# A change to a kernel

A Trainium2 kernel in raw Bass. Each change is traced through the code before it is run; then its result is given, and at the end why.

## The inputs

From the reference program:

~~~python
kernel_name = 'mk_gnn_ffn_d4_gnn_r32_e10b88'
~~~

The reference program's inputs, by name, type and shape:

~~~text
x: float32 [3125, 256]
src: int32 [53125]
dst: int32 [53125]
edge_attr_8: float32 [53125, 8]
edge_weight: float32 [53125]
L0_gnn_W: float32 [4, 256, 64]
L0_gnn_a_src: float32 [4, 64, 1]
L0_gnn_a_dst: float32 [4, 64, 1]
L0_ffn_router_w: float32 [8, 256]
L0_ffn_w1: float32 [8, 256, 256]
L0_ffn_b1: float32 [8, 256]
L0_ffn_w2: float32 [8, 256, 256]
L0_ffn_b2: float32 [8, 256]
L1_gnn_W_rel: float32 [256, 256]
L1_gnn_b_rel: float32 [256]
L1_gnn_W_root: float32 [256, 256]
L1_gnn_gamma: float32 [256]
L1_gnn_beta: float32 [256]
L1_ffn_W1: float32 [256, 1024]
L1_ffn_b1: float32 [1024]
L1_ffn_Wg: float32 [1024, 8]
L1_ffn_bg: float32 [8]
L1_ffn_Wd: float32 [8, 1024, 256]
L1_ffn_bd: float32 [8, 256]
L2_gnn_W1: float32 [256, 256]
L2_gnn_as1: float32 [256]
L2_gnn_ad1: float32 [256]
L2_gnn_b1: float32 [256]
L2_gnn_W2: float32 [256, 256]
L2_gnn_as2: float32 [256]
L2_gnn_ad2: float32 [256]
L2_gnn_b2: float32 [256]
L2_gnn_W3: float32 [256, 256]
L2_gnn_as3: float32 [256]
L2_gnn_ad3: float32 [256]
L2_gnn_b3: float32 [256]
L2_ffn_Wr: float32 [256, 8]
L2_ffn_br: float32 [8]
L2_ffn_ln_g: float32 [8, 256]
L2_ffn_ln_b: float32 [8, 256]
L2_ffn_W1: float32 [8, 256, 1024]
L2_ffn_b1: float32 [8, 1024]
L2_ffn_W2: float32 [8, 1024, 256]
L2_ffn_b2: float32 [8, 256]
L3_gnn_c1_w1: float32 [256, 256]
L3_gnn_c1_b1: float32 [256]
L3_gnn_c1_w2: float32 [256, 256]
L3_gnn_c1_b2: float32 [256]
L3_gnn_c1_g: float32 [256]
L3_gnn_c1_b: float32 [256]
L3_gnn_bn1_g: float32 [256]
L3_gnn_bn1_b: float32 [256]
L3_gnn_c2_w1: float32 [256, 256]
L3_gnn_c2_b1: float32 [256]
L3_gnn_c2_w2: float32 [256, 256]
L3_gnn_c2_b2: float32 [256]
L3_gnn_c2_g: float32 [256]
L3_gnn_c2_b: float32 [256]
L3_gnn_bn2_g: float32 [256]
L3_gnn_bn2_b: float32 [256]
L3_ffn_Wr: float32 [256, 8]
L3_ffn_br: float32 [8]
L3_ffn_W1: float32 [8, 256, 512]
L3_ffn_b1: float32 [8, 512]
L3_ffn_W2: float32 [8, 512, 256]
L3_ffn_b2: float32 [8, 256]
L3_ffn_gamma: float32 [256]
L3_ffn_beta: float32 [256]
~~~

## The kernel

This version passes the check below. Parts that the changes do not touch are left out, as marked.

~~~python
from contextlib import ExitStack
import concourse.bass as bass
from concourse import mybir
F32 = mybir.dt.float32
BF16 = mybir.dt.bfloat16
I32 = mybir.dt.int32
I16 = mybir.dt.int16
U16 = mybir.dt.uint16
ALU = mybir.AluOpType
ACT = mybir.ActivationFunctionType
AX_X = mybir.AxisListType.X
RMAX = bass.bass_isa.ReduceOp.max
PE, DVE, ACTIVATION = mybir.EngineType.PE, mybir.EngineType.DVE, mybir.EngineType.Activation
N, E, C = 3125, 53125, 256
P = 125
T = N // P
CH = E // P
KH = C // 128
GT = 5
NG = T // GT
GN = GT * P
PARTS = ((0, 3), (3, 2))
BLK = 20
TB = 5
GD = TB * BLK
GROUPS = -(-N // GD)
# ... lines 27 to 34 left out
BIG = 1.0e30
SPAN = 448
SPANS = tuple((a, min(a + SPAN, N)) for a in range(0, N, SPAN))
# ... lines 38 to 42 left out
class Phase:
    count = 0
# ... lines 45 to 58 left out
    def sb(self, name, shape, dt=F32):
        return self.stack.enter_context(self.nc.sbuf_tensor(self.tag + name, shape, dt))
    def psum(self, name, shape, dt=F32):
        return self.stack.enter_context(self.nc.psum_tensor(self.tag + name, shape, dt))
    def sem(self, name):
        self.sems.append(self.nc.alloc_semaphore(self.tag + name))
        return self.sems[-1]
    def block(self):
        return self.stack.enter_context(self.nc.Block())
class Steps:
    def __init__(self, eng, sem, base=0):
        self.eng, self.sem, self.base, self.n = eng, sem, base, 0
    def __call__(self, ins):
        self.n += 1
        ins.then_inc(self.sem, 1)
        self.eng.wait_ge(self.sem, self.base + self.n)
def tile(t):
    return bass.ds(t, 1)
def nodes(t, n=1):
    return bass.ds(t * P, n * P)
def rows(ap):
    return ap.rearrange("(t p) c -> p t c", p=P)
class Graph:
    def __init__(self, nc, stack):
        def sb(name, shape, dt=F32):
            return stack.enter_context(nc.sbuf_tensor(name, shape, dt))
# ... lines 85 to 87 left out
        self.weight = sb("edge_weight_col", [P, CH + PAD])
        self.iota = sb("node_number", [P, N + WIN], I16)
        self.ident = sb("identity", [128, 128])
        self.zeros = sb("zeros", [P, C + 2 * HEADS])
        self.ones = sb("ones", [128, P])
# ... lines 93 to 97 left out
        before = nc.s_assert_within(values[TB], 0, CH * BLOCKS)
# ... lines 99 to 112 left out
        count = eng.value_load(self.windows[0:1, 1, tile(r)], min_val=1, max_val=most)
        before = eng.value_load(self.windows[0:1, 2, tile(r)], min_val=0, max_val=most * ROUNDS)
# ... lines 115 to 136 left out
        ends = ph.sb("ends", [P, 2, CH])
# ... lines 138 to 142 left out
        both = ph.sb("both", [1, 2, 2, BLOCKS // 2])
        q = ph.sb("q", [1, 5, BLOCKS])
        qi = ph.sb("qi", [1, BLOCKS], I32)
        before = ph.sb("before", [1, BLOCKS], I32)
        round_ends = ph.sb("round_ends", [1, 2, ROUNDS])
        turned = ph.psum("turned", [1, 2, 2, 256])
        cleared = ph.sem("cleared")
# ... lines 150 to 153 left out
        step = ph.sem("step")
        ends_ready = ph.sem("ends_ready")
        joined = ph.sem("joined")
        reached = ph.sem("reached")
# ... lines 158 to 276 left out
    then(dve.scalar_tensor_tensor(out=var[:], in0=diff[:], scalar=0.25, in1=var[:], op0=ALU.mult, op1=ALU.add))
# ... lines 278 to 282 left out
def normalize(nc, g, X, XT, XN=None, unit_rows=False, twice=False, table=None):
# ... lines 284 to 294 left out
        turned = ph.psum("turned", [128, GT, 512])
        stat = ph.sem("stat")
        step = ph.sem("step")
# ... lines 298 to 302 left out
        stored = ph.sem("stored")
# ... lines 304 to 375 left out
def project(nc, g, XT, weight, out, bias=None, relu=False, table=None, fold=(), att=None):
# ... lines 377 to 381 left out
        vec = ph.sb("vec", [128, max(len(fold), 1), width])
        prod = ph.sb("prod", [128, width])
        b_all = ph.sb("b_all", [P, width])
        slot = ph.sb("slot", [128, GT, KH, P])
        acc = ph.psum("acc", [P, GT, 512])
        loaded = ph.sem("loaded")
        folded = ph.sem("folded")
# ... lines 389 to 392 left out
        stored = ph.sem("stored")
# ... lines 394 to 420 left out
            def feed(i, k):
                dve.tensor_copy(slot[:, k], XT[:, :, nodes(i * GT + k)]).then_inc(slot_ready, 1)
# ... lines 423 to 472 left out
def aggregate(nc, g, weights, M, AT):
    with Phase(nc) as ph:
        heavy = ph.sb("heavy", [ROWS, 4, T, GD])
        acc = ph.psum("acc", [128, 2, KH, 512])
# ... lines 477 to 485 left out
        def _(sp):
            def one(r, i, m):
                sp.wait_ge(added, r * KH + KH)
                for n in range(2):
                    slot = 2 * m + n
                    sp.dma_start(heavy[:, slot].rearrange("p h d -> p (h d)"), weights[bass.ds((r * 2 + n) * ROWS, ROWS), :]).then_inc(loaded[slot], 16)
# ... lines 492 to 496 left out
            def one(r, i, m):
                for n in range(2):
                    pe.wait_ge(loaded[2 * m + n], i * 16 + 16)
                for h in range(KH):
                    pe.wait_ge(kept, r * KH + h + 1)
                    for t in range(T):
                        last = pe.matmul(acc[:, m, h, 0:2 * GD], M[:, t, h * 128:(h + 1) * 128], heavy[0:P, 2 * m:2 * m + 2, t],
                                         start=(t == 0), stop=(t == T - 1))
                    last.then_inc(added, 1)
            over_pairs(pe, one)
        @block.scalar
        def _(act):
            def one(r, i, m):
                for h in range(KH):
                    act.wait_ge(added, (r + 2) * KH + h + 1)
                    act.activation(AT[:, h, bass.ds(r * (2 * GD), 2 * GD)], acc[:, m, h, 0:2 * GD], ACT.Copy).then_inc(kept, 1)
# ... lines 513 to 519 stand in the diff
        hi_i = ph.sb("hi_i", [P, CH + PAD], I32)
        hi = ph.sb("hi", [P, CH + PAD])
        lo = ph.sb("lo", [P, CH + PAD])
# ... lines 523 to 528 left out
        low = ph.sb("low", [P, 2, LEAD, P], BF16)
        low_more = ph.sb("low_more", [P, 2, P], BF16)
        heavy = ph.sb("heavy", [P, 2, PARTS_OF, LEAD, P], BF16)
        heavy_more = ph.sb("heavy_more", [P, 2, PARTS_OF, P], BF16)
        cell = ph.sb("cell", [P, 2, LEAD, BLK * T], BF16)
# ... lines 534 to 540 stand in the diff
        setup = ph.sem("setup")
        ready = ph.sem("ready")
        low_ready = ph.sem("low_ready")
# ... lines 544 to 547 left out
        block_kept = ph.sem("block_kept")
        flip_ready = ph.sem("flip_ready")
        flip_kept = ph.sem("flip_kept")
# ... lines 551 to 565 stand in the diff
            then(dve.tensor_copy(hi_i[:], scaled[:]))
            then(dve.tensor_scalar(hi_i[:], hi_i[:], 19, None, ALU.arith_shift_right))
            then(dve.tensor_copy(hi[:], hi_i[:]))
# ... lines 569 to 579 left out
            dve.sem_inc(block_kept, 2)
            dve.sem_inc(flip_kept, 4)
            def cells(out, b, c):
                dve.tensor_scalar(out, g.iota[:, 0:BLK * T], base[:, tile(b)], key[:, chunk_at(nc, c)], ALU.add, ALU.is_equal).then_inc(ready, 1)
            with dve.Fori(0, GROUPS) as j:
                for s, (first, rounds, before) in enumerate(g.blocks_of(nc, DVE, j)):
# ... lines 586 to 588 left out
                    dve.tensor_tensor(low[:, mine].rearrange("p a k n -> p (a k) n"), g.iota[:, 0:P].unsqueeze(1).to_broadcast([P, LEAD, P]),
                                      lo[:, chunk_at(nc, first, LEAD)].unsqueeze(2).to_broadcast([P, LEAD, P]), ALU.is_equal).then_inc(low_ready, 1)
# ... lines 591 to 605 left out
        def _(pe):
# ... lines 607 to 612 left out
            def loops(at, block_of):
                first = block_of * BLK
                for t in sorted({first // P, (first + BLK - 1) // P}):
                    lo, hi = max(first, t * P), min(first + BLK, t * P + P, LOOPED)
# ... lines 617 to 645 left out
            def turns(j):
                pe.wait_ge(block_kept, (j + 1) * TB + 2)
                for f, (a, e) in enumerate(FLIPS):
                    pe.wait_ge(flip_kept, j * len(FLIPS) + f + 1)
# ... lines 650 to 652 left out
            def step(j, looped=None):
# ... lines 654 to 662 left out
            for j in range(looped - 1):
                step(j, j + 1)
            with pe.Fori(looped - 1, GROUPS - 1) as j:
                step(j)
# ... lines 667 to 675 stand in the diff
                    for out, h in ((turned, 0), (sums[0:P, m], 1)):
                        last = act.activation(out[:, :, s * BLK:s * BLK + BLK].rearrange("p h d -> p d h"),
                                              acc[:, turn_of(nc, b), h, 0:BLK * T].rearrange("p a (d h) -> p (a d) h", h=T), ACT.Copy)
                    last.then_inc(block_kept, 1)
            def lays(j):
# ... lines 681 to 687 stand in the diff
                keeps(i * 2 + 1, i, 1)
                lays(i * 2 + 1)
# ... lines 690 to 694 left out
        def _(sp):
            sp.sem_inc(stored, 16)
            for m in range(2):
                sp.sem_inc(sums_stored[m], 16)
            with sp.Fori(0, GROUPS // 2) as i:
                for m in range(2):
                    j = i * 2 + m
# ... lines 702 to 711 stand in the diff
PIECES = ((0, 5), (5, 4), (9, 4), (13, 4))
def attend_edges(nc, g, table, a_dst, dst_flat, dst_row, X):
    W = C + HEADS
# ... lines 715 to 717 left out
    with Phase(nc) as ph:
# ... lines 719 to 726 left out
        index = ph.sb("index", [128, SETS, R_CH], I32)
# ... lines 728 to 730 left out
        spread = ph.sb("spread", [P, R_CH, P])
# ... lines 732 to 734 left out
        peak = ph.sb("peak", [P, SETS])
        minus = ph.sb("minus", [P, SETS])
        peak_of = ph.sb("peak_of", [P, T])
        factor = ph.sb("factor", [P, SETS, T])
        total = ph.sb("total", [P, T, W])
        den = ph.sb("den", [P, T, HEADS])
        acc = ph.psum("acc", [P, 2, 512])
# ... lines 742 to 748 left out
        step = ph.sem("step")
# ... lines 750 to 759 left out
        turned = ph.sem("turned")
# ... lines 761 to 763 left out
        raised = ph.sem("raised")
# ... lines 765 to 791 left out
            def one(r, m):
                pool.wait_ge(index_ready, r + 1)
                ended = pool.value_load(g.tiles[0:1, tile(r - 2), 2:3].rearrange("p r k -> p (r k)"), min_val=1, max_val=T * ROUNDS)
                for s, (lo, n) in enumerate(PIECES):
                    pool.wait_ge(spread_used, ended * NP + s + 1)
                    pool.nop(nofuse=True)
                    rows_of(r, m, lo, n)
# ... lines 799 to 812 left out
            def one(r, i, m):
                sp.wait_ge(ends_done, r + 1)
                sp.dma_start(dst_all[:, m], dst_row[bass.ds(r * GE, GE)].partition_broadcast(128)).then_inc(dst_loaded[m], 16)
# ... lines 816 to 834 left out
            def exponents(r, m):
                act.wait_ge(logit_ready, r + 1)
                act.activation(message[0:P, m, :, C:W], logit[:], ACT.Exp, bias=minus[:, m:m + 1]).then_inc(raised, 1)
            def one(r, i, m, coming):
                if coming > 0:
                    exponents(r + 1, (m + 1) % SETS)
                act.wait_ge(group_added, r + 1)
                act.activation(factor[:, m], peak_of[:], ACT.Exp, bias=minus[:, m:m + 1]).then_inc(factor_ready, 1)
                if coming >= SETS:
                    act.wait_ge(landed[m], (i + 1) * (16 * R_CH))
                    act.nop(nofuse=True)
                    indices(r + SETS, m)
                    ends_of(r + SETS, m, i + 1)
# ... lines 848 to 881 left out
            def spreads(r, t, v):
                for s, (lo, n) in enumerate(PIECES):
                    dve.wait_ge(spread_used, v * NP + s + 1)
                    dve.tensor_tensor(spread[:, lo:lo + n], g.iota[:, nodes(t)].unsqueeze(1).to_broadcast([P, n, P]),
                                      g.dstf[:, bass.ds(r * R_CH + lo, n)].unsqueeze(2).to_broadcast([P, n, P]),
                                      ALU.is_equal).then_inc(spread_ready, 1)
# ... lines 888 to 911 left out
            def one(r, i, m, coming):
                if coming > 0:
                    logits(r + 1, i + (m + 1) // SETS, (m + 1) % SETS, 0)
                    scales(r + 1, (m + 1) % SETS)
                (first, count, before), (first_next, _, _) = g.tiles_of(nc, DVE, r, 2)
                with dve.Fori(0, count) as q:
                    t = tile_at(nc, first, q)
                    v = before + q
                    after, t_after = visit_after(nc, r, q, first, count, first_next)
                    spreads(after, t_after, v + 1)
                    dve.wait_ge(factor_ready, r + 2)
                    dve.wait_ge(spread_used, v * NP + 2 * NP)
                    dve.tensor_tensor(peak_of[:, tile(t)], peak_of[:, tile(t)], peak[:, m:m + 1], ALU.max).then_inc(visit_added, 1)
                    o = total[:, tile(t), :].rearrange("p a c -> p (a c)")
                    dve.scalar_tensor_tensor(out=o, in0=o, scalar=factor[:, m, tile(t)], in1=acc[:, turn_of(nc, v), 0:W].rearrange("p a c -> p (a c)"),
                                             op0=ALU.mult, op1=ALU.add).then_inc(visit_added, 1)
                    dve.wait_ge(visit_added, v * 2 + 5)
                dve.sem_inc(group_added, 1)
# ... lines 930 to 967 left out
            def one(r, i, m, coming):
                if coming > 1:
                    terms(r + 2, (m + 2) % SETS, g.tiles_of(nc, PE, r + 2)[0])
                if coming > 0:
                    peaks(r + 1)
                (first, count, before), = g.tiles_of(nc, PE, r)
                with pe.Fori(0, count) as q:
                    v = before + q
                    at = acc[:, turn_of(nc, v), 0:W].rearrange("p a c -> p (a c)")
                    pe.wait_ge(visit_added, v * 2 + 1)
                    for s, (lo, n) in enumerate(PIECES):
                        pe.wait_ge(spread_ready, v * NP + s + 1)
                        pe.wait_ge(scaled, r * NP + s + 1)
                        for k in range(lo, lo + n):
                            last = pe.matmul(at, spread[:, k], message[0:P, m, k], start=(k == 0), stop=(k == R_CH - 1))
                        last.then_inc(spread_used, 1)
# ... lines 984 to 1002 left out
def route(nc, g, logits, picks, weight, guard=None):
    K = len(picks)
# ... lines 1005 to 1009 left out
        peak = ph.sb("peak", [P, T])
        key = ph.sb("key", [P, T])
        counted = ph.sem("counted")
        step = ph.sem("step")
        shifted = ph.sem("shifted")
        raised = ph.sem("raised")
# ... lines 1016 to 1049 left out
def place(nc, g, picks, owner, dest, plan):
    K = len(picks)
    KT = K * T
    MORE = N // UN
    UM = units_most(K)
    with Phase(nc) as ph:
        both = ph.sb("both", [P, T, NX])
# ... lines 1057 to 1064 left out
        shift = ph.sb("shift", [P, 1])
        row = ph.sb("row", [P, KT])
        begin_i = ph.sb("begin_i", [P, UM + 1], I32)
        begin = ph.sb("begin", [P, UM + 1])
# ... lines 1069 to 1080 left out
        taken = ph.sb("taken", [128, UM])
        whole = ph.sb("whole", [128, UM])
# ... lines 1083 to 1085 left out
        acc = ph.psum("acc", [P, 2, 512])
# ... lines 1087 to 1090 left out
        step = ph.sem("step")
# ... lines 1092 to 1193 left out
def split_rows(eng, out, in_, sem):
    eng.dma_start(out[0:WIDE], in_[0:WIDE]).then_inc(sem, 16)
    eng.dma_start(out[WIDE:P], in_[WIDE:P]).then_inc(sem, 16)
def collect_rows(nc, made, weight, K, X, keep=None):
# ... lines 1198 to 1205 left out
            def one(i, m):
                sp.wait_ge(used, i * (GT * K) + GT * K)
                for k in range(K):
                    split_rows(sp, got[:, m, k], made[bass.ds(wasted(K) + k * N + i * GN, GN), :].rearrange("(t p) c -> p t c", p=P), loaded[m])
# ... lines 1210 to 1243 left out
        turned = ph.psum("turned", [128, 512])
# ... lines 1245 to 1248 left out
        cleared = ph.sem("cleared")
# ... lines 1250 to 1374 left out
            def feed(v, first=False):
                dve.wait_ge(got_ready, v + unused + 1)
                if not first:
                    dve.wait_ge(unit_turned, v)
                dve.nop(nofuse=True)
                dve.tensor_copy(rows_in[:], got[0:P, slot_at(v, unused)].rearrange("p a c -> p (a c)")).then_inc(rows_ready, 1)
# ... lines 1381 to 1409 left out
def sparse_experts(nc, g, logits, XN, X, table, made, K, guard=None, keep=False, **weights):
    with ExitStack() as st:
        weight = st.enter_context(nc.sbuf_tensor(f"weight{Phase.count}", [P, T, K], F32))
        plan = st.enter_context(nc.sbuf_tensor(f"plan{Phase.count}", [P, 3, NX], I32))
# ... lines 1414 to 1420 left out
        collect_rows(nc, made, weight, K, X, keep=XN if keep else None)
def experts(nc, g, XT, share, out, w1, b1, w2, hidden, gain=None, offset=None, pairs=4, choose=None):
# ... lines 1423 to 1536 left out
        acc = ph.psum("acc", [128, 4, 512])
# ... lines 1538 to 1569 left out
def norm_over_nodes(nc, g, F, gamma, beta, relu, add=None):
# ... lines 1571 to 1574 left out
        minus = ph.sb("minus", [128, KH])
        var = ph.sb("var", [128, KH])
        root = ph.sb("root", [128, KH])
        scale = ph.sb("scale", [128, KH])
        shift = ph.sb("shift", [128, KH])
        tmp = ph.sb("tmp", [128, KH])
        loaded = ph.sem("loaded")
        step = ph.sem("step")
# ... lines 1583 to 1631 left out
        turned = ph.psum("turned", [P, GT, 512])
# ... lines 1633 to 1660 left out
def hidden_logits(nc, g, XT, w1, b1, wg, bg, logits):
    hidden = w1.shape[-1]
    HC = hidden // 128
    with Phase(nc) as ph:
# ... lines 1665 to 1678 left out
        turned = ph.sem("turned")
# ... lines 1680 to 1689 left out
        def _(pe):
            pe.wait_ge(loaded, 64)
            with pe.Fori(0, NG) as i:
# ... lines 1693 to 1705 left out
                for m, (first, count) in enumerate(PARTS):
# ... lines 1707 to 1711 left out
                    last.then_inc(turned, 1)
        @block.scalar
        def _(act):
            act.wait_ge(loaded, 64)
            with act.Fori(0, NG) as i:
                for m, (first, count) in enumerate(PARTS):
                    act.wait_ge(gate_done, i * 2)
                    for c in range(HC):
                        act.wait_ge(up_done, i * UP + m * HC + c + 1)
                        act.activation(hid[:, m, c, 0:count * P], up[:, c % 4, 0:count * P], ACT.Gelu,
                                       bias=b1s[:, c:c + 1]).then_inc(hid_ready, 1)
        @block.vector
        def _(dve):
            dve.wait_ge(loaded, 64)
            with dve.Fori(0, NG) as i:
                for m, (first, count) in enumerate(PARTS):
                    dve.wait_ge(gate_done, i * 2 + m + 1)
                    dve.wait_ge(turned, i * 2)
                    dve.tensor_scalar(gate_row[:, m, 0:count * P], gate[:, m, 0:count * P], bgs[:, 0:1], None, ALU.add).then_inc(row_ready, 1)
                for m, (first, count) in enumerate(PARTS):
# ... lines 1732 to 1933 stand in the diff
            pe.wait_ge(folded, FOLDS)
            for b, (lo, hi) in enumerate(SPANS):
# ... lines 1936 to 1966 stand in the diff
        slot = ph.sb("slot", [P, GT, C])
        raised = ph.sem("raised")
# ... lines 1969 to 1972 left out
        def _(act):
            with act.Fori(0, NG) as i:
                for k in range(GT):
                    act.wait_ge(slot_turned, i * GT + k + 1)
                    act.activation(slot[:, k], R[:, tile(i * GT + k), :].rearrange("p a c -> p (a c)"), ACT.Gelu).then_inc(raised, 1)
        if XT is not None:
            @block.tensor
            def _(pe):
                pe.sem_inc(slot_turned, GT)
                with pe.Fori(0, NG) as i:
                    for k in range(GT):
                        pe.wait_ge(raised, i * GT + k + 1)
# ... lines 1985 to 2006 left out
def route_whole(nc, g, XT, weight, bias, number, share):
    with Phase(nc) as ph:
# ... lines 2009 to 2019 left out
        peak = ph.sb("peak", [1, 1])
# ... lines 2021 to 2024 left out
        acc = ph.psum("acc", [P, 512])
        loaded = ph.sem("loaded")
        counted = ph.sem("counted")
        step = ph.sem("step")
# ... lines 2029 to 2031 left out
        raised = ph.sem("raised")
        top_ready = ph.sem("top_ready")
        spread = ph.sem("spread")
# ... lines 2035 to 2091 left out
        step = ph.sem("step")
# ... lines 2093 to 2113 left out
        minus = ph.sb("minus", [P, T])
# ... lines 2115 to 2118 left out
        step = ph.sem("step")
# ... lines 2120 to 2126 left out
        stored = ph.sem("stored")
# ... lines 2128 to 2220 left out
def build(nc, arrays, begin=0, end=8):
    d = {name: nc.dram_tensor("in_" + name, a.shape, mybir.dt.from_np(a.dtype), kind="ExternalInput").ap()
         for name, a in arrays.items()}
    result = nc.dram_tensor("out", (N, C), F32, kind="ExternalOutput").ap()
    edge_table = nc.dram_tensor("edge_table", (N, C + HEADS), F32, kind="Internal").ap()
# ... lines 2226 to 2232 stand in the diff
        XT = top.enter_context(nc.sbuf_tensor("XT", [128, KH, N], F32))
        g = Graph(nc, top)
        load_graph(nc, g, d["src"], d["dst"], d["edge_weight"], d["x"], X)
        if begin <= 0 < end:
            normalize(nc, g, X, XT)
            with ExitStack() as st:
                a_dst = st.enter_context(nc.sbuf_tensor("a_dst", [P, T, HEADS], F32))
                with ExitStack() as s2:
                    H = s2.enter_context(nc.sbuf_tensor("H", [P, T, C + 2 * HEADS], F32))
# ... lines 2242 to 2248 stand in the diff
                logits = st.enter_context(nc.sbuf_tensor("logits0", [P, T, NX], F32))
                normalize(nc, g, X, XT, XN, table=table)
                project(nc, g, XT, d["L0_ffn_router"], logits)
# ... lines 2252 to 2264 left out
        if begin <= 3 < end:
            with ExitStack() as st:
# ... lines 2267 to 2271 left out
                sparse_experts(nc, g, logits, XN, X, table, made, K=1, hidden=4 * C, w1=w1.unsqueeze(0), b1=b1.unsqueeze(1), w2=wd, b2=bd)
        if begin <= 4 < end:
            normalize(nc, g, X, XT, unit_rows=True)
# ... lines 2275 to 2281 stand in the diff
                        gelu_rows(nc, g, R, X=X)
        if begin <= 5 < end:
# ... lines 2284 to 2290 left out
        if begin <= 6 < end:
            with ExitStack() as st:
# ... lines 2293 to 2295 left out
                for n in "12":
                    c = "L3_gnn_c" + n
                    with ExitStack() as s2:
                        H = s2.enter_context(nc.sbuf_tensor("H3" + n, [P, T, C], F32))
# ... lines 2300 to 2324 left out
~~~

## The check

Each version is built for the chip and then run in the instruction-level simulator with its race detector on. The run must end, and the outputs must be finite and agree with the reference within bounds. A version can fail by a data race, a semaphore race, a deadlock, NaN or inf, wrong values, a read of memory that it has not written, or a refusal by the build. The simulator fills memory that was never written with NaN and refuses most reads of bytes that still belong to an earlier tile.

## Change 1, to the kernel above

~~~diff
--- before.py
+++ after.py
@@ -513,7 +513,7 @@
             over_pairs(act, one)
 FLIPS = tuple((a, min(a + 4, T)) for a in range(0, T, 4))
 ROWS = 128
-def count_edges(nc, g, counts, weights):
+def count_edges(nc, g, absent, turned_counts, weights):
     with Phase(nc) as ph:
         srcf = ph.sb("srcf", [P, CH + PAD])
         scaled = ph.sb("scaled", [P, CH + PAD])
@@ -534,7 +534,9 @@
         cell_more = ph.sb("cell_more", [P, 2, BLK * T], BF16)
         turned = ph.sb("turned", [P, T, GD])
         sums = ph.sb("sums", [ROWS, 2, T, GD])
-        total = ph.sb("total", [GD, N], U16)
+        total = ph.sb("total", [GD, N], BF16)
+        big = ph.sb("big", [GD, 1])
+        whole = ph.sb("whole", [128, T, GD], U16)
         acc = ph.psum("acc", [P, 2, 2, 512])
         flip = ph.psum("flip", [GD, 4, 512])
         based = ph.sem("based")
@@ -551,15 +553,26 @@
         cleared = ph.sem("cleared")
         stored = ph.sem("stored")
         sums_stored = [ph.sem(f"sums_stored{m}") for m in range(2)]
+        whole_ready = ph.sem("whole_ready")
+        whole_stored = ph.sem("whole_stored")
         block = ph.block()
         SETUP = 9 + 2 * PARTS_OF - 1
         @block.gpsimd
         def _(pool):
             pool.iota(base_i[:], pattern=[[BLK * T, BLOCKS]], base=0, channel_multiplier=0).then_inc(based, 1)
+            pool.memset(whole[:], 0.0).then_inc(whole_ready, 1)
+            pool.sem_inc(whole_stored, 16)
+            pool.wait_ge(whole_ready, 1)
+            with pool.Fori(0, GROUPS) as j:
+                pool.wait_ge(block_kept, j * TB + (TB + 2))
+                pool.wait_ge(whole_stored, j * 16 + 16)
+                pool.nop(nofuse=True)
+                pool.tensor_copy(whole[0:P], turned[:]).then_inc(whole_ready, 1)
         @block.vector
         def _(dve):
             then = Steps(dve, setup)
             dve.memset(sums[:], 0.0).then_inc(cleared, 1)
+            dve.memset(big[:], BIG).then_inc(cleared, 1)
             then(dve.tensor_copy(ident16[:], g.ident[0:P, 0:P]))
             then(dve.tensor_copy(srcf[:], g.src[0:P]))
             then(dve.tensor_scalar(scaled[:], srcf[:], 4195.0, None, ALU.mult))
@@ -667,9 +680,10 @@
             turns(GROUPS - 1)
         @block.scalar
         def _(act):
-            act.wait_ge(cleared, 1)
+            act.wait_ge(cleared, 2)
             def keeps(j, i, m):
                 act.wait_ge(sums_stored[m], i * 16 + 16)
+                act.wait_ge(whole_ready, j + 1)
                 for s in range(TB):
                     b = j * TB + s
                     act.wait_ge(block_used, b + 3)
@@ -681,7 +695,7 @@
                 act.wait_ge(stored, j * 16 + 16)
                 for f, (a, e) in enumerate(FLIPS):
                     act.wait_ge(flip_ready, j * len(FLIPS) + f + 1)
-                    act.activation(total[:, a * P:e * P], flip[:, f % 4, 0:(e - a) * P], ACT.Copy).then_inc(flip_kept, 1)
+                    act.activation(total[:, a * P:e * P], flip[:, f % 4, 0:(e - a) * P], ACT.Relu, scale=-BIG, bias=big[:, 0:1]).then_inc(flip_kept, 1)
             keeps(0, 0, 0)
             with act.Fori(0, GROUPS // 2 - 1) as i:
                 lays(i * 2)
@@ -702,10 +716,14 @@
                     sp.wait_ge(block_kept, j * TB + (TB + 2))
                     sp.dma_start(weights[bass.ds(j * ROWS, ROWS), :], sums[:, m].rearrange("p h d -> p (h d)")).then_inc(sums_stored[m], 16)
                     sp.wait_ge(flip_kept, (j + 1) * len(FLIPS) + 4)
-                    sp.dma_start(counts[bass.ds(j * GD, GD), :], total[:]).then_inc(stored, 16)
+                    sp.dma_start(absent[bass.ds(j * GD, GD), :], total[:]).then_inc(stored, 16)
+                    sp.wait_ge(whole_ready, j + 2)
+                    sp.nop(nofuse=True)
+                    sp.dma_start(turned_counts[:, bass.ds(j * GD, GD)].rearrange("(h n) d -> n h d", n=128), whole[:]).then_inc(whole_stored, 16)
             for m in range(2):
                 sp.wait_ge(sums_stored[m], 8 * GROUPS + 16)
             sp.wait_ge(stored, 16 * GROUPS + 16)
+            sp.wait_ge(whole_stored, 16 * GROUPS + 16)
 PARTS_OF = 3
 FROM = 3
 SETS = 3
@@ -1732,202 +1750,207 @@
                     dve.wait_ge(turned, i * 2 + m + 1)
                     dve.tensor_copy(logits[:, bass.ds(i * GT + first, count), :],
                                     back[:, m, 0:count * NX].rearrange("p (t e) -> p t e", e=NX)).then_inc(kept, 1)
-def attend_nodes(nc, g, counts, XT, weight, a_src, a_dst, bias, out):
-    W = 6
+SLOTS_E = 5
+PASSES = (3, 7, 11, 15, 18)
+def attend_nodes(nc, g, absent, turned_counts, XT, weight, a_src, a_dst, bias, out):
+    UNITS = NG * T
     with Phase(nc) as ph:
-        e_room = ph.sb("e_room", [128, 2, N])
-        e = e_room[0:P]
+        e = ph.sb("e", [128, SLOTS_E, GN])
+        room_e = e[:].rearrange("p k n -> p (k n)")
         taken = [0]
         def room(n):
             taken[0] += n
-            return e_room[:, 1, taken[0] - n:taken[0]]
-        w = room(KH * (C + 1)).rearrange("p (h n) -> p h n", h=KH)
+            return room_e[:, taken[0] - n:taken[0]]
+        w = room(KH * (C + 2)).rearrange("p (h n) -> p h n", h=KH)
         vec = room(2 * C).rearrange("p (a n) -> p a n", a=2)
         prod = room(C)
         col = room(KH)
         wide = room(KH * P).rearrange("p (h n) -> p h n", h=KH)
-        x_tile = room(GT * KH * P).rearrange("p (k h n) -> p k h n", k=GT, h=KH)
-        H = ph.sb("H", [P, T, C + 1])
+        x_tile = ph.sb("x_tile", [128, GT, KH, P])
+        diag = x_tile[0:P]
+        H = ph.sb("H", [P, T, C + 2])
         S = ph.sb("S", [P, N])
-        count = ph.sb("count", [P, 3, N], U16)
-        pen = ph.sb("pen", [P, N], BF16)
-        e_low = ph.sb("e_low", [P, N])
-        eT = ph.sb("eT", [P, 4, 4, P])
-        peak = ph.sb("peak", [P, 2])
-        low = ph.sb("low", [P, T])
-        minus = ph.sb("minus", [P, 2])
-        den = ph.sb("den", [P, 2])
+        pen = ph.sb("pen", [P, 2, N], BF16)
+        reached = ph.sb("reached", [P, N], BF16)
+        count = ph.sb("count", [128, SLOTS_E, GN], U16)
+        shift = ph.sb("shift", [P, 2, 2, GN])
+        s_col = ph.sb("s_col", [P, T])
+        s_low = ph.sb("s_low", [P, T])
+        d_col = ph.sb("d_col", [P, T])
+        peak = ph.sb("peak", [P, T])
+        both = ph.sb("both", [P, GT, 2])
+        den = ph.sb("den", [P, GT])
         b_all = ph.sb("b_all", [P, C])
-        turned = ph.psum("turned", [P, 4, 512])
-        acc = ph.psum("acc", [P, 2, 512])
-        count_ready = [ph.sem(f"count_ready{k}") for k in range(3)]
-        count_free = ph.sem("count_free")
+        acc = ph.psum("acc", [P, GT, 512])
+        spread = ph.psum("spread", [P, 3, 512])
         loaded = ph.sem("loaded")
+        pen_loaded = [ph.sem(f"pen_loaded{k}") for k in range(2)]
+        count_loaded = [ph.sem(f"count_loaded{k}") for k in range(SLOTS_E)]
+        step = ph.sem("step")
         folded = ph.sem("folded")
         s_done = ph.sem("s_done")
         s_kept = ph.sem("s_kept")
         x_tile_ready = ph.sem("x_tile_ready")
         projected = ph.sem("projected")
         h_kept = ph.sem("h_kept")
-        pen_made = ph.sem("pen_made")
+        columns_ready = ph.sem("columns_ready")
         masked = ph.sem("masked")
-        minus_step = ph.sem("minus_step")
+        diag_ready = ph.sem("diag_ready")
+        shift_done = ph.sem("shift_done")
+        shift_kept = ph.sem("shift_kept")
         low_ready = ph.sem("low_ready")
-        e_low_ready = ph.sem("e_low_ready")
         leaky_ready = ph.sem("leaky_ready")
         raised = ph.sem("raised")
         weighed = ph.sem("weighed")
-        run_turned = ph.sem("run_turned")
-        run_kept = ph.sem("run_kept")
-        run_used = ph.sem("run_used")
-        den_ready = ph.sem("den_ready")
+        unit_used = ph.sem("unit_used")
         acc_free = ph.sem("acc_free")
         block = ph.block()
-        RUNS = -(-T // 4)
         FOLDS = 5 * KH
-        banks = [turned[:, b] for b in range(4)] + [acc[:, 0]]
-        def over_tiles(eng, one, begin=0):
-            with eng.Fori(begin, T // W) as i:
-                for k in range(W):
-                    one(i * W + k, i, k)
-            one(T - 1, T // W, 0)
         @block.sync
         def _(sp):
             sp.dma_start(w[:, :, 0:C], weight.rearrange("(h p) n -> p h n", p=128)).then_inc(loaded, 16)
             sp.dma_start(vec[:, 0], a_src.partition_broadcast(128)).then_inc(loaded, 16)
             sp.dma_start(vec[:, 1], a_dst.partition_broadcast(128)).then_inc(loaded, 16)
             sp.dma_start(b_all[:], bias.partition_broadcast(P)).then_inc(loaded, 16)
-            def one(t, i, k):
-                sp.wait_ge(count_free, t + 1)
-                sp.dma_start(count[:, k % 3], counts[nodes(t), :]).then_inc(count_ready[k % 3], 16)
-            over_tiles(sp, one)
+            def tile_pen(t):
+                if t < T:
+                    if t >= 2:
+                        sp.wait_ge(masked, t - 1)
+                    split_rows(sp, pen[:, t % 2], absent[nodes(t), :], pen_loaded[t % 2])
+            def unit_count(v):
+                if v < UNITS:
+                    if v >= SLOTS_E:
+                        sp.wait_ge(weighed, v - SLOTS_E + 1)
+                    q, a = divmod(v, T)
+                    sp.dma_start(count[:, v % SLOTS_E], turned_counts[a * 128:(a + 1) * 128, q * GN:(q + 1) * GN]).then_inc(count_loaded[v % SLOTS_E], 16)
+            tile_pen(0)
+            tile_pen(1)
+            for v in range(SLOTS_E):
+                unit_count(v)
+            for t in range(GT):
+                tile_pen(t + 2)
+            for q in range(NG):
+                for u in range(T):
+                    unit_count(q * T + u + SLOTS_E)
+                    if u in PASSES:
+                        tile_pen((q + 1) * GT + PASSES.index(u) + 2)
         @block.vector
         def _(dve):
-            dve.sem_inc(count_free, 3)
-            dve.sem_inc(acc_free, 2)
-            then = Steps(dve, folded)
+            then = Steps(dve, step)
+            fold = Steps(dve, folded)
             dve.wait_ge(loaded, 64)
             for h in range(KH):
-                then(dve.tensor_tensor(prod, w[:, h, 0:C], vec[:, 0], ALU.mult))
-                then(dve.tensor_reduce(col[:, h:h + 1], prod, AX_X, ALU.add))
-                then(dve.tensor_scalar(wide[:, h], g.ones[:], col[:, h:h + 1], None, ALU.mult))
-                then(dve.tensor_tensor(prod, w[:, h, 0:C], vec[:, 1], ALU.mult))
-                then(dve.tensor_reduce(w[:, h, C:C + 1], prod, AX_X, ALU.add))
-            def feed(begin, end):
-                with dve.Fori(begin, end) as i:
-                    for k in range(GT):
-                        dve.wait_ge(projected, i * GT + k + 1)
-                        dve.tensor_copy(x_tile[:, k], XT[:, :, nodes(i * GT + k)]).then_inc(x_tile_ready, 1)
-            def lows(begin, end, count):
-                dve.wait_ge(h_kept, GT + end)
-                dve.tensor_scalar(low[:, begin:end], H[:, begin:end, C], 0.2, None, ALU.mult).then_inc(low_ready, 1)
-                dve.wait_ge(low_ready, count)
-            def d_of(t):
-                return H[:, tile(t), C:C + 1].rearrange("p a c -> p (a c)")
-            def mask(t, i, k, before=None):
-                s = k % 2
-                dve.wait_ge(count_ready[k % 3], (i * 2 + k // 3 + 1) * 16)
-                dve.tensor_scalar(pen[:], count[:, k % 3], 0.0, -BIG, ALU.is_equal, ALU.mult).then_inc(pen_made, 1)
-                dve.wait_ge(pen_made, t + 1)
-                if before is not None:
-                    dve.wait_ge(run_turned, before * RUNS)
+                fold(dve.tensor_tensor(prod, w[:, h, 0:C], vec[:, 0], ALU.mult))
+                fold(dve.tensor_reduce(w[:, h, C:C + 1], prod, AX_X, ALU.add))
+                fold(dve.tensor_scalar(wide[:, h], g.ones[:], w[:, h, C:C + 1], None, ALU.mult))
+                fold(dve.tensor_tensor(prod, w[:, h, 0:C], vec[:, 1], ALU.mult))
+                fold(dve.tensor_reduce(w[:, h, C + 1:C + 2], prod, AX_X, ALU.add))
+            def feed(i):
+                for k in range(GT):
+                    dve.wait_ge(projected, i * GT + k + 1)
+                    dve.tensor_copy(x_tile[:, k], XT[:, :, (i * GT + k) * P:(i * GT + k + 1) * P]).then_inc(x_tile_ready, 1)
+            def highest(t):
+                dve.wait_ge(pen_loaded[t % 2], (t // 2 + 1) * 32)
+                dve.wait_ge(masked, t)
                 dve.nop(nofuse=True)
-                dve.tensor_tensor_reduce(out=e[:, s], in0=S[:], in1=pen[:], scale=1.0, scalar=0.0, op0=ALU.add,
-                                         op1=ALU.max, accum_out=peak[:, s:s + 1]).then_inc(masked, 1)
-                dve.wait_ge(masked, t + 1)
-                then = Steps(dve, minus_step, t * 3)
-                then(dve.tensor_scalar(peak[:, s:s + 1], peak[:, s:s + 1], d_of(t), None, ALU.add))
-                then(dve.scalar_tensor_tensor(out=peak[:, s:s + 1], in0=peak[:, s:s + 1], scalar=0.2, in1=peak[:, s:s + 1],
-                                              op0=ALU.mult, op1=ALU.max))
-                then(dve.tensor_scalar(minus[:, s:s + 1], peak[:, s:s + 1], -1.0, None, ALU.mult))
-            def leaky(t, k):
-                dve.wait_ge(e_low_ready, t + 1)
-                dve.scalar_tensor_tensor(out=e[:, k % 2], in0=e[:, k % 2], scalar=d_of(t), in1=e_low[:], op0=ALU.add, op1=ALU.max).then_inc(leaky_ready, 1)
-            def one(t, i, k, begins=True, masks=True, ends=True):
-                s = k % 2
-                if begins:
-                    leaky(t, k)
-                if masks:
-                    mask(t + 1, i, k + 1, before=t)
-                dve.wait_ge(raised, t + 1)
-                dve.tensor_tensor_reduce(out=e[:, s], in0=e[:, s], in1=count[:, k % 3], scale=1.0, scalar=0.0, op0=ALU.mult,
-                                         op1=ALU.add, accum_out=den[:, s:s + 1]).then_inc(weighed, 1)
-                dve.wait_ge(weighed, t + 1)
-                dve.tensor_scalar(den[:, s:s + 1], den[:, s:s + 1], 1e-16, None, ALU.add).then_inc(count_free, 1)
-                dve.wait_ge(count_free, t + 4)
-                dve.reciprocal(den[:, s:s + 1], den[:, s:s + 1]).then_inc(den_ready, 1)
-                if ends:
-                    end(t - 1, k - 1, through=t)
-            def end(t, k, through):
-                s = k % 2
-                dve.wait_ge(den_ready, through)
-                dve.wait_ge(run_used, through * RUNS)
-                dve.scalar_tensor_tensor(out=out[:, tile(t), :].rearrange("p a c -> p (a c)"), in0=acc[:, s, 0:C], scalar=den[:, s:s + 1],
-                                         in1=b_all[:], op0=ALU.mult, op1=ALU.add).then_inc(acc_free, 1)
-            feed(0, 2)
-            dve.wait_ge(s_kept, len(SPANS))
-            lows(0, GT, 1)
-            mask(0, 0, 0)
-            feed(2, NG - 1)
-            leaky(0, 0)
-            feed(NG - 1, NG)
-            lows(GT, T, 2)
-            for k in range(W):
-                one(k, 0, k, begins=k > 0, ends=k > 0)
-            with dve.Fori(1, T // W) as i:
-                for k in range(W):
-                    one(i * W + k, i, k)
-            one(T - 1, T // W, 0, masks=False)
-            end(T - 1, 0, through=T)
+                dve.tensor_tensor_reduce(out=reached[:], in0=S[:], in1=pen[:, t % 2], scale=1.0, scalar=0.0, op0=ALU.subtract,
+                                         op1=ALU.max, accum_out=peak[:, t:t + 1]).then_inc(masked, 1)
+            def shifts(q):
+                p, d = peak[:, q * GT:(q + 1) * GT], d_col[:, q * GT:(q + 1) * GT]
+                dve.wait_ge(masked, (q + 1) * GT)
+                then(dve.tensor_tensor(p, p, d, ALU.add))
+                then(dve.scalar_tensor_tensor(out=p, in0=p, scalar=0.2, in1=p, op0=ALU.mult, op1=ALU.max))
+                then(dve.tensor_tensor(both[:, :, 0], d, p, ALU.subtract))
+                then(dve.scalar_tensor_tensor(out=both[:, :, 1], in0=d, scalar=0.2, in1=p, op0=ALU.mult, op1=ALU.subtract))
+                if q:
+                    dve.wait_ge(shift_done, q)
+                dve.nop(nofuse=True)
+                dve.tensor_tensor(diag.rearrange("p k h n -> p (k h) n"), g.ident[0:P, 0:P].unsqueeze(1).to_broadcast([P, 2 * GT, P]),
+                                  both[:].rearrange("p k a -> p (k a)").unsqueeze(2).to_broadcast([P, 2 * GT, P]), ALU.mult).then_inc(diag_ready, 1)
+            def leaky(q, u):
+                v = q * T + u
+                dve.wait_ge(low_ready, v + 1)
+                o = e[0:P, v % SLOTS_E]
+                dve.scalar_tensor_tensor(out=o, in0=shift[:, q % 2, 0], scalar=s_col[:, u:u + 1], in1=o, op0=ALU.add, op1=ALU.max).then_inc(leaky_ready, 1)
+            def weigh(q, u):
+                v = q * T + u
+                k = v % SLOTS_E
+                dve.wait_ge(raised, v + 1)
+                dve.wait_ge(count_loaded[k], (v // SLOTS_E + 1) * 16)
+                dve.nop(nofuse=True)
+                dve.scalar_tensor_tensor(out=e[0:P, k], in0=e[0:P, k], scalar=3.0, in1=count[0:P, k], op0=ALU.min, op1=ALU.mult).then_inc(weighed, 1)
+            def end(q):
+                dve.wait_ge(unit_used, (q + 1) * T)
+                then(dve.tensor_scalar(den[:], acc[:, :, C:C + 1].rearrange("p k a -> p (k a)"), 1e-16, None, ALU.add))
+                then(dve.reciprocal(den[:], den[:]))
+                for k in range(GT):
+                    dve.scalar_tensor_tensor(out=out[:, q * GT + k], in0=acc[:, k, 0:C], scalar=den[:, k:k + 1],
+                                             in1=b_all[:], op0=ALU.mult, op1=ALU.add).then_inc(acc_free, 1)
+            for i in range(NG):
+                feed(i)
+                if i == 0:
+                    dve.wait_ge(s_kept, len(SPANS))
+                highest(i)
+            dve.wait_ge(h_kept, T + GT)
+            then(dve.tensor_copy(s_col[:], H[:, :, C]))
+            then(dve.tensor_scalar(s_low[:], s_col[:], 0.2, None, ALU.mult))
+            then(dve.tensor_copy(d_col[:], H[:, :, C + 1]))
+            dve.memset(H[:, :, C:C + 1], 1.0).then_inc(columns_ready, 1)
+            shifts(0)
+            for q in range(NG):
+                for u in range(T):
+                    leaky(q, u)
+                    if u == 1 and q:
+                        end(q - 1)
+                    if u:
+                        weigh(q, u - 1)
+                    if u in PASSES and q < NG - 1:
+                        highest((q + 1) * GT + PASSES.index(u))
+                    if u == PASSES[-1] + 1 and q < NG - 1:
+                        shifts(q + 1)
+                weigh(q, T - 1)
+            end(NG - 1)
         @block.scalar
         def _(act):
-            def spread_low(t, k):
-                act.wait_ge(masked, t + 1)
-                act.wait_ge(leaky_ready, t)
-                act.activation(e_low[:], e[:, k % 2], ACT.Identity, bias=low[:, tile(t)], scale=0.2).then_inc(e_low_ready, 1)
-            def exponents(t, k):
-                s = k % 2
-                act.wait_ge(leaky_ready, t + 1)
-                act.wait_ge(minus_step, t * 3 + 3)
-                act.activation(e[:, s], e[:, s], ACT.Exp, bias=minus[:, s:s + 1]).then_inc(raised, 1)
-            def keep(t, begin, end):
-                for r in range(begin, end):
-                    n = min(4, T - 4 * r)
-                    act.wait_ge(run_used, t * RUNS + max(r - 3, 0))
-                    act.wait_ge(run_turned, t * RUNS + r + 1)
-                    act.activation(eT[:, r % 4, 0:n], turned[:, r % 4, 0:n * P].rearrange("p (a n) -> p a n", a=n),
-                                   ACT.Copy).then_inc(run_kept, 1)
-            def one(t, k, coming=2):
-                keep(t, 0, 4)
-                if coming > 0:
-                    exponents(t + 1, k + 1)
-                keep(t, 4, RUNS - 1)
-                if coming > 1:
-                    spread_low(t + 2, k + 2)
-                keep(t, RUNS - 1, RUNS)
             for b, (lo, hi) in enumerate(SPANS):
                 act.wait_ge(s_done, b + 1)
-                act.activation(S[:, lo:hi], banks[b % GT][:, 0:hi - lo], ACT.Copy).then_inc(s_kept, 1)
+                act.activation(S[:, lo:hi], acc[:, b % GT, 0:hi - lo], ACT.Copy).then_inc(s_kept, 1)
             act.wait_ge(s_kept, len(SPANS))
             act.sem_inc(h_kept, GT)
-            def keep_h(begin, end):
-                with act.Fori(begin, end) as i:
-                    for k in range(GT):
-                        act.wait_ge(projected, (i + 1) * GT + k + 1)
-                        act.activation(H[:, tile(i * GT + k), :].rearrange("p a c -> p (a c)"), banks[k][:, 0:C + 1],
-                                       ACT.Copy).then_inc(h_kept, 1)
-            keep_h(0, NG - 2)
-            act.wait_ge(low_ready, 1)
-            spread_low(0, 0)
-            keep_h(NG - 2, NG)
-            exponents(0, 0)
-            act.wait_ge(low_ready, 2)
-            spread_low(1, 1)
-            with act.Fori(0, T // W - 1) as i:
-                for k in range(W):
-                    one(i * W + k, k)
-            for t in range(T - 1 - W, T):
-                one(t, t % W, coming=min(T - 1 - t, 2))
+            with act.Fori(0, NG) as i:
+                for k in range(GT):
+                    act.wait_ge(projected, (i + 1) * GT + k + 1)
+                    act.activation(H[:, tile(i * GT + k), :].rearrange("p a c -> p (a c)"), acc[:, k, 0:C + 2],
+                                   ACT.Copy).then_inc(h_kept, 1)
+            act.wait_ge(columns_ready, 1)
+            def keep_shift(q):
+                act.wait_ge(shift_done, q + 1)
+                for j in range(3):
+                    n = min(2, GT - 2 * j)
+                    act.activation(shift[:, q % 2, :, 2 * j * P:(2 * j + n) * P].rearrange("p a (t n) -> p a t n", t=n),
+                                   spread[:, j, 0:n * 2 * P].rearrange("p (t a n) -> p a t n", t=n, a=2), ACT.Copy).then_inc(shift_kept, 1)
+                act.wait_ge(shift_kept, 3 * (q + 1))
+            def low(q, u):
+                v = q * T + u
+                if v >= SLOTS_E:
+                    act.wait_ge(unit_used, v - SLOTS_E + 1)
+                act.activation(e[0:P, v % SLOTS_E], shift[:, q % 2, 1], ACT.Identity, bias=s_low[:, u:u + 1]).then_inc(low_ready, 1)
+            def exponents(q, u):
+                v = q * T + u
+                o = e[0:P, v % SLOTS_E]
+                act.wait_ge(leaky_ready, v + 1)
+                act.activation(o, o, ACT.Exp).then_inc(raised, 1)
+            keep_shift(0)
+            low(0, 0)
+            for q in range(NG):
+                for u in range(T):
+                    if u < T - 1:
+                        low(q, u + 1)
+                    elif q < NG - 1:
+                        low(q + 1, 0)
+                    exponents(q, u)
+                    if u == T - 3 and q < NG - 1:
+                        keep_shift(q + 1)
         @block.tensor
         def _(pe):
             pe.sem_inc(projected, GT)
@@ -1936,31 +1959,37 @@
                 if b >= GT:
                     pe.wait_ge(s_kept, b - GT + 1)
                 for h in range(KH):
-                    last = pe.matmul(banks[b % GT][:, 0:hi - lo], wide[:, h], XT[:, h, lo:hi], start=(h == 0), stop=(h == KH - 1))
+                    last = pe.matmul(acc[:, b % GT, 0:hi - lo], wide[:, h], XT[:, h, lo:hi], start=(h == 0), stop=(h == KH - 1))
                 last.then_inc(s_done, 1)
             with pe.Fori(0, NG) as i:
                 for k in range(GT):
                     pe.wait_ge(x_tile_ready, i * GT + k + 1)
                     pe.wait_ge(h_kept, i * GT + k + 1)
                     for h in range(KH):
-                        last = pe.matmul(banks[k][:, 0:C + 1], x_tile[:, k, h], w[:, h], start=(h == 0), stop=(h == KH - 1))
+                        last = pe.matmul(acc[:, k, 0:C + 2], x_tile[:, k, h], w[:, h], start=(h == 0), stop=(h == KH - 1))
                     last.then_inc(projected, 1)
             pe.wait_ge(h_kept, T + GT)
-            def one(t, i, k):
-                s = k % 2
-                pe.wait_ge(weighed, t + 1)
-                for r in range(RUNS):
-                    pe.wait_ge(run_kept, t * RUNS + max(r - 3, 0))
-                    for a in range(4 * r, min(4 * r + 4, T)):
-                        last = pe.transpose(turned[:, r % 4, (a % 4) * P:(a % 4 + 1) * P], e[:, s, a * P:(a + 1) * P], g.ident[0:P, 0:P])
-                    last.then_inc(run_turned, 1)
-                pe.wait_ge(acc_free, t + 1)
-                for r in range(RUNS):
-                    pe.wait_ge(run_kept, t * RUNS + r + 1)
-                    for a in range(4 * r, min(4 * r + 4, T)):
-                        last = pe.matmul(acc[:, s, 0:C], eT[:, r % 4, a % 4], H[:, a, 0:C], start=(a == 0), stop=(a == T - 1))
-                    last.then_inc(run_used, 1)
-            over_tiles(pe, one)
+            pe.wait_ge(columns_ready, 1)
+            def spreads(q):
+                pe.wait_ge(diag_ready, q + 1)
+                if q:
+                    pe.wait_ge(shift_kept, 3 * q)
+                for k in range(GT):
+                    last = pe.matmul(spread[:, k // 2, k % 2 * 2 * P:(k % 2 + 1) * 2 * P], g.ones[0:P, 0:P], diag[:, k].rearrange("p a n -> p (a n)"),
+                                     start=True, stop=True)
+                last.then_inc(shift_done, 1)
+            spreads(0)
+            for q in range(NG):
+                if q:
+                    pe.wait_ge(acc_free, q * GT)
+                for u in range(T):
+                    v = q * T + u
+                    if u == PASSES[-1] + 3 and q < NG - 1:
+                        spreads(q + 1)
+                    pe.wait_ge(weighed, v + 1)
+                    for k in range(GT):
+                        last = pe.matmul(acc[:, k, 0:C + 1], e[0:P, v % SLOTS_E, k * P:(k + 1) * P], H[:, u, 0:C + 1], start=(u == 0), stop=(u == T - 1))
+                    last.then_inc(unit_used, 1)
 def gelu_rows(nc, g, R, XT=None, X=None):
     with Phase(nc) as ph:
         turned = ph.psum("turned", [128, GT, 512])
@@ -2226,7 +2255,8 @@
     dst_row = nc.dram_tensor("dst_row", (E,), I16, kind="Internal").ap()
     table = nc.dram_tensor("node_table", (N, C), F32, kind="Internal").ap()
     made = nc.dram_tensor("made", (wasted(2) + 2 * N, C), F32, kind="Internal").ap()
-    counts = nc.dram_tensor("edge_counts", (GROUPS * GD, N), U16, kind="Internal").ap()
+    absent = nc.dram_tensor("edge_absent", (GROUPS * GD, N), BF16, kind="Internal").ap()
+    turned_counts = nc.dram_tensor("edge_counts", (T * 128, GROUPS * GD), U16, kind="Internal").ap()
     weights = nc.dram_tensor("edge_sums", (GROUPS * ROWS, T * GD), F32, kind="Internal").ap()
     with ExitStack() as top:
         X = top.enter_context(nc.sbuf_tensor("X", [P, T, C], F32))
@@ -2242,7 +2272,7 @@
                     project(nc, g, XT, d["L0_gnn_W"], H, fold=((HEADS, d["L0_gnn_a_src"]), (HEADS, d["L0_gnn_a_dst"])),
                             table=((edge_table, 0, C + HEADS),), att=a_dst)
                 attend_edges(nc, g, edge_table, a_dst, d["dst_flat"], dst_row, X)
-            count_edges(nc, g, counts, weights)
+            count_edges(nc, g, absent, turned_counts, weights)
         if begin <= 1 < end:
             with ExitStack() as st:
                 XN = st.enter_context(nc.sbuf_tensor("XN0", [P, T, C], F32))
@@ -2275,7 +2305,7 @@
             for n in "123":
                 with ExitStack() as st:
                     R = st.enter_context(nc.sbuf_tensor("R2" + n, [P, T, C], F32))
-                    attend_nodes(nc, g, counts, XT, *(d[f"L2_gnn_{name}{n}"] for name in ("W", "as", "ad", "b")), R)
+                    attend_nodes(nc, g, absent, turned_counts, XT, *(d[f"L2_gnn_{name}{n}"] for name in ("W", "as", "ad", "b")), R)
                     if n < "3":
                         gelu_rows(nc, g, R, XT=XT)
                     else:
~~~

### Trace

1. Hunks in order.
   - `count_edges` signature takes `absent, turned_counts`.
   - Buffers: `total` becomes BF16; `big` [GD,1] and `whole` [128,T,GD] U16 are new.
   - New semaphores `whole_ready`, `whole_stored`; Pool gains a memset and a copy loop; DVE memsets `big`.
   - ACT waits `cleared` 2 and `whole_ready`; `lays` uses Relu with scale -BIG and bias `big`.
   - SP stores `absent` and `whole`, with one more final wait.
   - `attend_nodes` is rewritten: five `e`/`count` slots, `pen` pairs, `shift`, PSUM `acc` (5 banks) and `spread` (3 banks).
   - `build` declares the two DRAM tensors and passes them.

2. `whole` handshake. The memset makes `whole_ready` 1, and copy j makes it j+2. ACT `keeps(j)` waits j+1, so j=0 waits only for the memset, j=1 for copy 0 and j=31 for copy 30: `turned` is not overwritten under Pool. Copy j waits `block_kept` 5j+7, the same level as PE's `(j + 1) * TB + 2`. `whole_stored` starts at 16 and copy j waits 16j+16, so store j-1 has landed; the end is 16*32+16 = 528, matching the last SP wait. The seed increment precedes copy 0, and store 0 follows copy 0, so no store can stand in for the seed.

3. Does that ring lock? `keeps(j+1)` needs copy j, which needs store j-1, which needs `flip_kept` for group j-1. ACT issues `lays(j-1)`, `keeps(j)`, `lays(j)`, `keeps(j+1)`, so the need points backward. No cycle.

4. Layout and bytes. `turned[p,t,d]` is turned into `total[d, t*P+p]`, so partition is source. The store puts `whole[n,h,d]` at row h*128+n, column j*100+d. Rows 125 to 127 of `whole` come from the memset. GROUPS is 32, so 3200 columns are written and 3125 read. Growth in this phase is 5000+4 bytes per partition; LEAD and PAD are left out, so the total cannot be formed.

5. Penalty. fma(count, -1e30, 1e30) gives 1e30 for 0, exactly 0 for 1, and negative above; Relu makes those 0. `big` is covered by `cleared` ≥ 2, as two DVE increments are needed. BF16 holds 1e30 in range.

6. Setup of `attend_nodes`. The room in `e` uses 516+512+256+2+250 = 1536 of 3125 floats. ACT's first write into it, `low(0,0)`, follows `columns_ready`, which DVE issues after `h_kept` 30, so every matmul reading `w` is done. `diag` overlays `x_tile`; `shifts(0)` follows the same wait. Phase SBUF falls (old about 110 KB, new about 92 KB). PSUM is 5+3 = 8 banks, exactly 16 KiB.

7. Spans: seven, at most 448 wide. b=5 waits `s_kept` 1 and b=6 waits 2. Projection: `projected` starts at 5, feed i=1,k=0 waits 6, so matmul (0,0) has finished with the slot. H column C holds the source score and C+1 the destination score; both are copied with waits before `dve.memset(H[:, :, C:C+1], 1.0)`, and PE waits `columns_ready`. The 257-wide matmul fits a bank.

8. Penalty tiles. Each takes two DMAs, 32 in all; t=0 waits 32, t=24 waits 13*32 = 416. SP waits `masked` t-1 before reusing a slot. Prelude: pens 0 to 6 go out, the last at `masked` 5. At q=0,u=3 SP waits `weighed` 4, then pen 7 wants `masked` 6; DVE does `highest(5)` at u=3 with pen 5 loaded, then `weigh(0,3)` at u=4. At q=3 pens 22 to 24 go out and 25, 26 are skipped; q=4 issues none. `highest` runs 5+20 = 25 times.

9. Does writing `reached` in BF16 hurt? `peak` is an fp32 accumulator output. Even were it rounded, it cancels between numerator and denominator, and reached exponentials stay near 1, below the clamp 3.0. The accumulation is a max. Closed on values.

10. Algebra. `both` holds d-p and 0.2d-p. `low` gives 0.2s+0.2d-p, and `leaky` takes the max with s+d-p: leaky ReLU minus peak. An unreached large exponential is clamped to at most 3, then multiplied by count 0. The ones column supplies `den`, and 1e-16 is added as before.

11. Shift path. The broadcast order (k a) matches diag (k h). ones.T @ diag[:,k] lands at bank k//2, columns 0 to 249 or 250 to 499. The second `start=True` in a bank clears bits, not data, as the Trainium skill's "PSUM — Partial Sum Buffer" states, and nothing accumulates there. `keep_shift` copies j=0,1 with two tiles and j=2 with one, reordered t,a to a,t. `spreads(q+1)` waits `shift_kept` 3(q+1); `diag` is rewritten after `shift_done` q+1. Shift buffer q%2 is overwritten after `exponents(q,22)`, later than every leaky of q-1.

12. Main pipeline. v=0: low(0), low(1), exp(0) after leaky(0), then leaky(1), weigh(0). v=5: low waits `unit_used` 1, so slot 0 is free; the count 5 load waits `weighed` 1. Middle v=60: low waits 56, count_loaded[0] wants 13*16 = 208, being loads 0,5,...,60. Last v=124: count_loaded[4] wants 25*16 = 400.

13. Pass boundary as a lock suspicion. At q=1,u=1 DVE waits `unit_used` 25; unit 24 needs only `weigh(0,24)`, already issued. PE at v=25 waits `acc_free` 5, given by `end(0)`. `leaky(1,1)` needs low v=26, which needs `unit_used` 22. `shifts(1)` is at DVE u=19, `spreads(1)` at PE u=21, `keep_shift(1)` at ACT u=22, low(1,0) at u=24: each follows its producer. DVE reads `acc` only after PE stopped there, and PE restarts only after five increments; meanwhile PE writes only `spread` banks.

14. Same-engine reuse. The Trainium skill's "VectorE: DVE Perf Modes" warns that DRAIN does not make read-after-write safe. Every DVE statistic feeding the next op goes through `then`, `fold` or a `masked` wait, and from one pass to the next `both` and `den` are rewritten only after PE and ACT round trips. Operands are legal: Pool touches only SBUF, PSUM inputs are single, lhsT and rhs start at partition 0.

15. Weighing. No race, cycle or unwritten read is found. The unformed total in `count_edges` and builder handling of the BF16 `reached` output remain as small risks. The riskiest new access is ACT's overwrite of `turned` beside Pool's copy, closed by `act.wait_ge(whole_ready, j + 1)`; next is DVE reading `acc`, closed by `unit_used` and `acc_free`. A pass is forecast.

Verdict before the run: it passes the check (chance of passing: 84 in 100).

### Result

The version produced NaN or inf.

~~~text
NonfiniteError: dt.float32@p28_e_set:[[3125, 125], [1, 625]]_acted has 305 nonfinite elements, 0.39039999999999997%
~~~

## Trying a fix

The message names `e`: row length 3125 is `SLOTS_E` times 625, and the pattern covers slot 0. An activation left 305 of 125 x 625 = 78125 elements nonfinite. `low` only adds finite terms, so `act.activation(o, o, ACT.Exp)` is the likely writer. `highest` leaves unreached sources out of its maximum, while `low` and `leaky` no longer carry the penalty, so an unreached pair can lie more than about 88 above the peak and its fp32 exponential is inf. Steps 10 and 9 relied on the clamp in `weigh`, which comes after Exp. The limit has to act on the exponent, after both leaky branches are joined. `leaky` is the one place for that; 1.0 keeps every result below 3.0.

~~~diff
--- before.py
+++ after.py
@@ -1872,5 +1872,6 @@
                 dve.wait_ge(low_ready, v + 1)
                 o = e[0:P, v % SLOTS_E]
-                dve.scalar_tensor_tensor(out=o, in0=shift[:, q % 2, 0], scalar=s_col[:, u:u + 1], in1=o, op0=ALU.add, op1=ALU.max).then_inc(leaky_ready, 1)
+                then(dve.scalar_tensor_tensor(out=o, in0=shift[:, q % 2, 0], scalar=s_col[:, u:u + 1], in1=o, op0=ALU.add, op1=ALU.max))
+                dve.tensor_scalar(o, o, 1.0, None, ALU.min).then_inc(leaky_ready, 1)
             def weigh(q, u):
                 v = q * T + u
~~~

Exp now sees at most 1.0, so it yields at most 2.72. Reached pairs stay at or near 0 and are unchanged; unreached ones are still multiplied by count 0. The wait in `then` orders the join before the clamp, and `leaky_ready` still rises once per unit, after the clamp. No memory is added, and `step` grows by 125 in unrolled code. The remaining risk is a wrong peak that the inf revealed and the clamp would turn into wrong values. Chance of passing: 83 in 100.

The patched version passed the check.

The run confirms that bounding the exponent removes the inf, and the feared wrong peak did not show; the patched version was not run on a chip. This removes the nonfinite write that the check refuses, at one more VectorE instruction and wait per unit. By the code's arithmetic the output was probably right without it, so the patch mainly quiets the check. The old 3.0 limit now changes nothing. "The one place" is too strong: a ScalarE step before Exp could bound it too, and so could a limit on each of the two leaky branches before they are joined. "Reached pairs stay at or near 0" is false: they may lie far below.

## Why change 1 failed

The rule that decides comes from the check: an `activation` may not write a nonfinite value, even one that a later instruction would make finite. `weigh` waits for `raised`, so its `min` sees only what Exp has already stored.

Before the change the mask itself protected these lines. `S` plus `pen` went into `e`, so at a destination with any source an absent pair reached Exp hugely negative and gave 0.

By the code's arithmetic min(inf, 3) times count 0 is 0, so a chip would likely return the right output. That was not run.

The trace in hindsight. Step 10 went wrong: "An unreached large exponential is clamped to at most 3, then multiplied by count 0." It judged only the value left after `weigh` and assumed that the exponential before it was finite.

Step 9's "reached exponentials stay near 1, below the clamp 3.0" bounds only the reached entries, and only from above: a reached source far below the peak gives an exponential near 0.

The removed lines showed the loss. The old `tensor_tensor_reduce` wrote the masked sum into `e[:, s]`, and after the 0.2 slope of the leaky maximum an absent entry stood at about -2e29. The new one writes the masked sum only to `reached`, which nothing reads. The clamp at 3.0 was itself a sign that large values were expected. How large they get depends on the inputs, which are not printed, but no printed line bounds them.

Step 11 misnames one buffer: what is overwritten after `exponents(q,22)` is `shift[:, (q + 1) % 2]`, by `keep_shift(q + 1)`, not buffer q%2. The overwritten buffer was last read by the units of q-1, so the conclusion stands. Step 13's "meanwhile PE writes only `spread` banks" is also wrong: `spreads(q+1)` comes before the last units of pass q, so while `end(q)` reads `acc`, PE writes nothing and is held at `acc_free` or has finished. The handshakes recounted in steps 2, 8, 12 and 13 hold up.

To carry over. When a softmax's mask moves from before the exponential to after it, while the maximum is still taken over the kept entries alone, bound the exponent of the excluded ones before the Exp, unless the inputs are known to keep it below about 88. A later min or a multiply by zero does not keep the intermediate finite.
